# A change to a kernel

A Trainium2 kernel in Tile for eight cores. Each change is traced through the code before it is run; then its result is given, and at the end why.

## The inputs

From the reference program:

~~~python
kernel_name = 'mk_adj_ffn_d1_adj_r2_a2bb0b'
_drawn_inputs = setup_float32
def setup_float32(seed: int=0):
    np.random.seed(seed)
    _w = jnp.asarray
    def _rec_inputs():
        import jax
        import jax.numpy as jnp
        _gk = jax.random.key(0)
        x = -0.0002928 + 1 * jax.random.normal(jax.random.fold_in(_gk, 1), (2048, 256), jnp.float32)
        _w = (1.0 + jnp.arange(2048, dtype=jnp.float32)) ** (-0.5)
        _w = _w / _w.mean()
        _pij = jnp.clip(0.00195312 * _w[:, None] * _w[None, :], 0.0, 1.0)
        _a = jax.random.uniform(jax.random.fold_in(_gk, 2), (2048, 2048)) < _pij
        _a = jnp.logical_or(_a, jnp.eye(2048, dtype=bool))
        _af = _a.astype(jnp.float32)
        _af = _af * jax.random.uniform(jax.random.fold_in(_gk, 3), (2048, 2048), jnp.float32, 0.05, 1)
        adj = _af
        return (x, adj)
    x, adj = _rec_inputs()
    def _L0_gnn_setup():
        import jax, jax.numpy as jnp
        import numpy as np
        N = 4096
        DIN = 256
        DOUT = 256
        key = jax.random.key(0)
        k1, k2, k3 = jax.random.split(key, 3)
        x = jax.random.normal(k1, (N, DIN), dtype=jnp.float32)
        adj = jax.random.uniform(k2, (N, N), dtype=jnp.float32)
        W = jax.random.normal(k3, (DIN, DOUT), dtype=jnp.float32) * (1.0 / np.sqrt(DIN))
        b = jnp.zeros((DOUT,), dtype=jnp.float32)
        return {'x': x, 'adj': adj, 'W': W, 'b': b}
    _L0_gnn_all = _L0_gnn_setup()
    _L0_gnn_in = {k: v for k, v in _L0_gnn_all.items() if k in ('W', 'b')}
    del _L0_gnn_all
    def _L0_ffn_setup():
        import jax, jax.numpy as jnp
        import numpy as np
        TOP_K = 2
        key = jax.random.key(0)
        ks = jax.random.split(key, 4)
        B, S, D, H, E = (2, 2048, 256, 1024, 8)
        scale_in = 1.0 / np.sqrt(D)
        scale_h = 1.0 / np.sqrt(H)
        return {'x': jax.random.normal(ks[0], (B, S, D), dtype=jnp.float32), 'gate_w': jax.random.normal(ks[1], (D, E), dtype=jnp.float32) * scale_in, 'gate_b': jnp.zeros((E,), dtype=jnp.float32), 'w1': jax.random.normal(ks[2], (E, D, H), dtype=jnp.float32) * scale_in, 'b1': jnp.zeros((E, H), dtype=jnp.float32), 'w2': jax.random.normal(ks[3], (E, H, D), dtype=jnp.float32) * scale_h, 'b2': jnp.zeros((E, D), dtype=jnp.float32)}
    _L0_ffn_all = _L0_ffn_setup()
    _L0_ffn_in = {k: v for k, v in _L0_ffn_all.items() if k in ('gate_w', 'gate_b', 'w1', 'b1', 'w2', 'b2')}
    del _L0_ffn_all
    return {'x': x, 'adj': adj, 'L0_gnn_W': _L0_gnn_in['W'], 'L0_gnn_b': _L0_gnn_in['b'], 'L0_ffn_gate_w': _L0_ffn_in['gate_w'], 'L0_ffn_gate_b': _L0_ffn_in['gate_b'], 'L0_ffn_w1': _L0_ffn_in['w1'], 'L0_ffn_b1': _L0_ffn_in['b1'], 'L0_ffn_w2': _L0_ffn_in['w2'], 'L0_ffn_b2': _L0_ffn_in['b2']}
def setup_float32(seed=0):
    import zlib
    import numpy as np
    out = dict(_drawn_inputs(seed))
    spreads = {'L0_gnn_b': (0.0, 0.1),
     'L0_ffn_gate_b': (0.0, 0.1),
     'L0_ffn_b1': (0.0, 0.296),
     'L0_ffn_b2': (0.0, 0.1)}
    factors = {}
    for name, (base, spread) in spreads.items():
        noise = np.random.default_rng([zlib.crc32(name.encode()), seed]).standard_normal(out[name].shape)
        drawn = base * np.exp(spread * noise) if base else spread * noise
        out[name] = jnp.asarray(drawn.astype(out[name].dtype))
    for name, factor in factors.items():
        out[name] = (out[name] * factor).astype(out[name].dtype)
    return out
def setup_inputs():
    return {k: jnp.asarray(v).astype(jnp.bfloat16) for k, v in setup_float32(0).items()}
~~~

## The kernel

This version passes the check below.

~~~python
import contextlib
import types
import concourse.bass as bass
import concourse.tile as tile
from concourse import mybir
from concourse.libnrt import PhysicalAddress, get_dma_mask_from_physical, logical_to_physical_core_id
F32 = mybir.dt.float32
BF = mybir.dt.bfloat16
ALU = mybir.AluOpType
ACTF = mybir.ActivationFunctionType
ENG = mybir.EngineType
P = 128
EPS = 1e-5
C = 104
BIG = 512.0
def input_shard_spec():
    return {"adj": (("core_a", "core_b", "hbm"), None)}
def kernel(tc, ins, outs):
    nc = tc.nc
    x, adj = ins["x"], ins["adj"]
    W, bg = ins["L0_gnn_W"], ins["L0_gnn_b"]
    gw, gb = ins["L0_ffn_gate_w"], ins["L0_ffn_gate_b"]
    w1, b1, w2, b2 = ins["L0_ffn_w1"], ins["L0_ffn_b1"], ins["L0_ffn_w2"], ins["L0_ffn_b2"]
    out = outs[0]
    groups = [list(range(8))]
    pid = nc.scalar.partition_id()
    def after(dma, inst):
        tc.add_manual_dep(dma.ins, inst.ins.name,
                          mybir.DependencyInfo(mybir.DependencyClass.Sync, mybir.DependencyReason.DATA),
                          reason="bulk load behind the exchange")
    def later(inst, first):
        tc.add_manual_dep(inst.ins, first.ins.name,
                          mybir.DependencyInfo(mybir.DependencyClass.NoSync, mybir.DependencyReason.DATA),
                          reason="issue order")
    with tc.sbuf_pool(name="const", bufs=1) as cp, tc.sbuf_pool(name="work", bufs=1) as wp, \
         tc.sbuf_pool(name="rot", bufs=2) as rp, tc.psum_pool(name="ps", bufs=1) as pp:
        def big(shape, dt, name):
            return pp.tile(shape, dt, name=name, tag="w", bufs=3)
        def small(shape, dt, name):
            return pp.tile(shape, dt, name=name, tag="s", bufs=1)
        with tc.manual_schedule(engines={ENG.PE, ENG.DVE, ENG.Activation}):
            cuts = [0, 768, 1280, 1792, 2048]
            adj_sb = [cp.tile([P, 2, cuts[k + 1] - cuts[k]], BF, name=f"adj_sb{k}") for k in range(4)]
            adj_v = adj[:, :].rearrange("(p c) j -> p c j", c=2)
            x_own = cp.tile([P, 2, 256], BF, name="x_own")
            xcuts = [0, 4, 6, 8]
            x_sb = [cp.tile([P, xcuts[k + 1] - xcuts[k], 2, 256], BF, name=f"x_sb{k}") for k in range(3)]
            W_sb = cp.tile([P, 2, 256], BF, name="W_sb")
            for k in range(4):
                nc.sync.dma_start(out=adj_sb[k][:], in_=adj_v[:, :, cuts[k]:cuts[k + 1]])
            nc.scalar.dma_start(out=x_own[:], in_=x[bass.ds(pid * 256, 256), :].rearrange("(p c) d -> p c d", c=2))
            x_v = x[:, :].rearrange("(r p c) d -> p r c d", r=8, c=2)
            w1_sb = cp.tile([P, 8, 2, 1024], BF, name="w1_sb")
            w2_sb = cp.tile([P, 8, 8, 256], BF, name="w2_sb")
            for k in range(3):
                if k == 2:
                    nc.sync.dma_start(out=W_sb[:], in_=W[:, :].rearrange("(c p) n -> p c n", p=P))
                x_load = nc.sync.dma_start(out=x_sb[k][:], in_=x_v[:, xcuts[k]:xcuts[k + 1]])
            idb = cp.tile([P, P], BF, name="idb")
            idf = cp.tile([P, P], F32, name="idf")
            tri = cp.tile([P, P], BF, name="tri")
            iota = cp.tile([P, C], F32, name="iota")
            ones_b = cp.tile([P, 256], BF, name="ones_b")
            eps_t = cp.tile([P, 1], F32, name="eps_t")
            junk = wp.tile([P, 4], F32, name="junk")
            own = cp.tile([P, 2, 256], BF, name="own")
            near = cp.tile([P, 2, 256], BF, name="near")
            far = [cp.tile([P, 6, 256], BF, name=f"far{c}") for c in range(2)]
            nc.vector.memset(ones_b[:], 1.0)
            nc.vector.memset(eps_t[:], EPS)
            bg_sb = cp.tile([P, 256], BF, name="bg_sb")
            b1_sb = cp.tile([P, P], BF, name="b1_sb")
            b2_sb = cp.tile([P, 256], BF, name="b2_sb")
            gate = cp.tile([P, 2, P], BF, name="gate")
            nc.vector.memset(bg_sb[:], 0.0)
            nc.vector.memset(b1_sb[:], 0.0)
            nc.vector.memset(b2_sb[:], 0.0)
            nc.vector.memset(gate[:], 0.0)
            nc.vector.memset(near[:], 0.0)
            for c in range(2):
                nc.vector.memset(far[c][:], 0.0)
            nc.scalar.activation(out=junk[:, 0:1], in_=eps_t[:], func=ACTF.Sqrt)
            nc.gpsimd.memset(idb[:], 0.0)
            nc.gpsimd.affine_select(out=idb[:], in_=idb[:], compare_op=ALU.not_equal, fill=1.0, base=0,
                                    pattern=[[-1, P]], channel_multiplier=1)
            nc.gpsimd.memset(idf[:], 0.0)
            nc.gpsimd.affine_select(out=idf[:], in_=idf[:], compare_op=ALU.not_equal, fill=1.0, base=0,
                                    pattern=[[-1, P]], channel_multiplier=1)
            nc.gpsimd.dma_start(out=bg_sb[0:1], in_=bg[:].unsqueeze(0))
            gw_sb = cp.tile([P, 2, 8], BF, name="gw_sb")
            nc.gpsimd.dma_start(out=gw_sb[:], in_=gw[:, :].rearrange("(c p) n -> p c n", p=P))
            gb_sb = cp.tile([P, 8], BF, name="gb_sb")
            nc.gpsimd.dma_start(out=gb_sb[:], in_=gb[:].partition_broadcast(P))
            nc.gpsimd.dma_start(out=b1_sb[0:64], in_=b1[:, :].rearrange("e (c p) -> (e c) p", p=P))
            nc.gpsimd.dma_start(out=b2_sb[0:8], in_=b2[:, :])
            mv = wp.tile([P, 2, 2], F32, name="mv")
            st = wp.tile([P, 2, 6], F32, name="st")
            rn = wp.tile([P, 3, 2], F32, name="rn")
            part = wp.tile([P, 2, 4], F32, name="part")
            sd = wp.tile([P, 2], F32, name="sd")
            junk3 = [[wp.tile([P, cuts[q + 1] - cuts[q]], BF, name=f"junk3_{c}{q}") for q in range(4)] for c in range(2)]
            rs = wp.tile([P, 2], F32, name="rs")
            junk2 = wp.tile([P, 768], BF, name="junk2")
            adjT = cp.tile([P, 16, 256], BF, name="adjT")
            warm = pp.tile([P, 512], F32, name="warm", tag="a0")
            nc.vector.memset(rn[:, 2], 1.0)
            def heat(n, into=None):
                for _ in range(n):
                    nc.tensor.matmul((into or warm)[:, 0:256], lhsT=ones_b[:, 0:P], rhs=ones_b[:], start=True, stop=True)
            tps = {}
            def flip(k0, n):
                for k in range(k0, k0 + n):
                    if k % 4 == 0:
                        tps[k // 4] = big([P, 4, 256], BF, "tp") if k < 12 else pp.tile([P, 4, 256], BF, name="tp", tag="y", bufs=2)
                    r, cj = k // 2, k % 2
                    q = max(i for i in range(4) if cuts[i] <= r * 256)
                    lo = r * 256 - cuts[q]
                    for ci in range(2):
                        nc.tensor.transpose(tps[k // 4][:, k % 4, ci * P:(ci + 1) * P], adj_sb[q][:, ci, lo + cj:lo + 256:2], idb[:])
            def rowsum(out, q, c):
                n = cuts[q + 1] - cuts[q]
                nc.vector.tensor_scalar(out=junk3[c][q][:], in0=adj_sb[q][:, c], scalar1=1.0, scalar2=0.0, op0=ALU.mult, op1=ALU.add,
                                        accum_out=out)
            def rowpart(q):
                n = cuts[q + 1] - cuts[q]
                rowsum(part[:, 0, q:q + 1], q, 0)
                nc.scalar.activation(out=junk2[:, 0:n], in_=adj_sb[q][:, 1], func=ACTF.Copy, accum_out=part[:, 1, q:q + 1])
            heat(13)
            flip(0, 6)
            rowpart(0)
            flip(6, 4)
            rowpart(1)
            for c in range(2):
                nc.vector.bn_stats(out=st[:, c], in_=x_own[:, c])
            for c in range(2):
                nc.vector.bn_aggr(out=mv[:, c], in_=st[:, c])
            flip(10, 4)
            rowpart(2)
            nc.scalar.activation(out=sd[:], in_=mv[:, :, 1], func=ACTF.Sqrt, bias=eps_t[:])
            flip(14, 2)
            for c in range(2):
                rowsum(part[:, c, 3:4], 3, c)
            nc.vector.tensor_reduce(out=rs[:], in_=part[:], axis=mybir.AxisListType.X, op=ALU.add)
            nc.vector.reciprocal(rn[:, 0], sd[:])
            posm = wp.tile([P, 2], F32, name="posm")
            pre = wp.tile([P, 2], F32, name="pre")
            sq = wp.tile([P, 2], F32, name="sq")
            dinv = wp.tile([P, 2], F32, name="dinv")
            rnm = wp.tile([P, 3, 2], F32, name="rnm")
            scal = wp.tile([P, 3, 2], F32, name="scal")
            nc.vector.tensor_scalar(out=pre[:], in0=rs[:], scalar1=1.2e-38, scalar2=None, op0=ALU.max)
            nc.vector.scalar_tensor_tensor(out=rn[:, 1], in0=mv[:, :, 0], scalar=-1.0, in1=rn[:, 0], op0=ALU.mult, op1=ALU.mult)
            nc.scalar.copy(adjT[:, 0:2], tps[0][:, 0:2])
            nc.scalar.activation(out=sq[:], in_=pre[:], func=ACTF.Sqrt)
            nc.scalar.copy(adjT[:, 2:4], tps[0][:, 2:4])
            nc.scalar.copy(adjT[:, 4:6], tps[1][:, 0:2])
            nc.vector.tensor_scalar(out=posm[:], in0=rs[:], scalar1=0.0, scalar2=None, op0=ALU.is_gt)
            nc.vector.tensor_tensor(out=rnm[:], in0=rn[:], in1=posm[:].unsqueeze(1).broadcast_to([P, 3, 2]), op=ALU.mult)
            nc.vector.reciprocal(dinv[:], sq[:])
            ready = nc.vector.tensor_tensor(out=scal[:], in0=rnm[:], in1=dinv[:].unsqueeze(1).broadcast_to([P, 3, 2]), op=ALU.mult)
            after(x_load, ready)
            for kind, e in [(k, e) for e in range(6) for k in "12"] + [("1", 6), ("1", 7), ("2", 6), ("2", 7)]:
                if kind == "1":
                    w_load = nc.sync.dma_start(out=w1_sb[:, e], in_=w1[e].rearrange("(c p) h -> p c h", p=P))
                else:
                    w_load = nc.sync.dma_start(out=w2_sb[:, e], in_=w2[e].rearrange("(c p) d -> p c d", p=P))
                later(w_load, x_load)
            ab = wp.tile([P, 8, 2, 2], F32, name="ab")
            with tc.collective(replica_groups=groups, shared_outs=[ab[:]], sems=1) as cc:
                cc.remote_dma_broadcast_einops(ab[:].rearrange("p r k c -> p r (k c)"), scal[:, 0:2].rearrange("p k c -> p (k c)"),
                                               remote_sem=cc.sems[0], repeat="R p f -> S p R f")
                cc.wait_inc(cc.sems[0], 16, acquire=[ab[:]])
            nc.gpsimd.memset(tri[:], 1.0)
            nc.gpsimd.affine_select(out=tri[:], in_=tri[:], compare_op=ALU.is_gt, fill=0.0, base=0,
                                    pattern=[[1, P]], channel_multiplier=-1)
            nc.gpsimd.affine_select(out=tri[:], in_=tri[:], compare_op=ALU.not_equal, fill=-BIG, base=0,
                                    pattern=[[-1, P]], channel_multiplier=1)
            nc.gpsimd.iota(iota[:], pattern=[[1, C]], base=-int(BIG), channel_multiplier=0,
                                 allow_small_or_imprecise_dtypes=True)
            heat(9)
            sT_ps = small([6, P], F32, "sT_ps")
            nc.tensor.transpose(sT_ps[:], scal[:].rearrange("p k c -> p (k c)"), idf[:])
            u_ps = [pp.tile([P, 256], F32, name="u_ps", tag="y", bufs=2) for _ in range(2)]
            def seed(ci):
                nc.tensor.matmul(u_ps[ci][:], lhsT=idb[:], rhs=x_own[:, ci], start=True, stop=False)
                nc.tensor.matmul(u_ps[ci][:], lhsT=ones_b[:, 0:P], rhs=bg_sb[:], start=False, stop=False)
            seed(0)
            heat(1)
            mine = wp.tile([6, P], F32, name="mine")
            nc.scalar.copy(mine[:], sT_ps[:])
            nc.scalar.copy(adjT[:, 6:8], tps[1][:, 2:4])
            dB = cp.tile([P, 2, P], F32, name="dB")
            dB_ps = small([P, 2, P], F32, "dB_ps")
            for ci in range(2):
                nc.tensor.matmul(dB_ps[:, ci], lhsT=idf[0:6, 4 + ci:5 + ci].broadcast_to([6, P]), rhs=mine[:], start=True, stop=True)
            nc.vector.tensor_copy(adjT[:, 8:12], tps[2][:])
            nc.vector.tensor_copy(adjT[:, 12:14], tps[3][:, 0:2])
            xs = cp.tile([P, 16, 256], BF, name="xs")
            sup = [[pp.tile([P, P], F32, name=f"supA{dc}", tag=f"a{dc}") for dc in range(2)],
                   [big([P, P], F32, f"supB{dc}") for dc in range(2)]]
            second = iter(range(16))
            def prop(ci, k, dcs=(0, 1)):
                for dc in dcs:
                    nc.tensor.matmul(sup[ci][dc][:], lhsT=xs[:, k, dc * P:(dc + 1) * P], rhs=adjT[:, k, ci * P:(ci + 1) * P],
                                     start=(k == 0), stop=(k == 15))
            for k in range(16):
                r, c = k // 2, k % 2
                q = max(i for i in range(3) if xcuts[i] <= r)
                a_, b_ = ab[:, r, 0, c:c + 1], ab[:, r, 1, c:c + 1]
                if k % 3 == 2:
                    nc.scalar.activation(out=xs[:, k], in_=x_sb[q][:, r - xcuts[q], c], func=ACTF.Identity, scale=a_, bias=b_)
                else:
                    nc.vector.tensor_scalar(out=xs[:, k], in0=x_sb[q][:, r - xcuts[q], c], scalar1=a_, scalar2=b_,
                                                     op0=ALU.mult, op1=ALU.add)
                if k == 1:
                    nc.vector.tensor_copy(adjT[:, 14:16], tps[3][:, 2:4])
                if k == 2:
                    nc.scalar.copy(dB[:], dB_ps[:])
                prop(0, k)
                for _ in range({2: 2, 3: 1, 6: 1, 9: 1, 12: 1}.get(k, 0)):
                    prop(1, next(second))
            warm2 = big([P, 256], F32, "warm2")
            supT = wp.tile([P, 2, 2, P], BF, name="supT")
            x1b = wp.tile([P, 2, 256], BF, name="x1b")
            mv2 = wp.tile([P, 2, 2], F32, name="mv2")
            st2 = wp.tile([P, 2, 6], F32, name="st2")
            x1T = wp.tile([P, 2, 2, P], BF, name="x1T")
            gmean = wp.tile([P, 8], F32, name="gmean")
            gcf = wp.tile([P, 2, 8], F32, name="gcf")
            ghl = wp.tile([P, 2, 2, 8], BF, name="ghl")
            std = wp.tile([P, 2], F32, name="std")
            r2 = wp.tile([P, 2], F32, name="r2")
            nmr = wp.tile([P, 1], F32, name="nmr")
            hr2 = wp.tile([P, 2], F32, name="hr2")
            lg = wp.tile([P, 2, 8], F32, name="lg")
            m8 = wp.tile([P, 2, 8], F32, name="m8")
            selb = wp.tile([P, 2, 8], BF, name="selb")
            hb = wp.tile([P, 2, 256], BF, name="hb")
            nm = wp.tile([P, 2], F32, name="nm")
            th = wp.tile([P, 2, 8], F32, name="th")
            def scaled(ci):
                for dc in range(2):
                    nc.vector.tensor_tensor(out=supT[:, ci, dc], in0=sup[ci][dc][:], in1=dB[:, ci], op=ALU.mult)
            def update(ci):
                for dc in range(2):
                    nc.tensor.matmul(u_ps[ci][:], lhsT=supT[:, ci, dc], rhs=W_sb[:, dc], start=False, stop=(dc == 1))
                nc.vector.tensor_tensor(out=x1b[:, ci], in0=u_ps[ci][:], in1=x_own[:, ci], op=ALU.max)
            def flipped(ci, ps):
                for dc in range(2):
                    nc.tensor.transpose(ps[:, dc], x1b[:, ci, dc * P:(dc + 1) * P], idb[:])
                nc.scalar.copy(x1T[:, ci], ps[:])
            def stats(ci):
                nc.vector.bn_aggr(out=mv2[:, ci], in_=st2[:, ci])
                nc.scalar.activation(out=std[:, ci:ci + 1], in_=mv2[:, ci, 1:2], func=ACTF.Sqrt, bias=eps_t[:])
            def logits(ci, ps):
                for n, (hl, dc) in enumerate([(0, 0), (0, 1), (1, 0), (1, 1)]):
                    nc.tensor.matmul(ps[:], lhsT=x1T[:, ci, dc], rhs=ghl[:, hl, dc], start=(n == 0), stop=(n == 3))
            def best(ci, ps):
                nc.vector.scalar_tensor_tensor(out=lg[:, ci], in0=gb_sb[:], scalar=std[:, ci:ci + 1], in1=ps[:],
                                               op0=ALU.mult, op1=ALU.add)
                nc.vector.max(out=m8[:, ci], in_=lg[:, ci])
            gsum_ps = small([P, 8], F32, "gsum_ps")
            for dc in range(2):
                nc.tensor.matmul(gsum_ps[:], lhsT=ones_b[:, 0:P], rhs=gw_sb[:, dc], start=(dc == 0), stop=(dc == 1))
            nc.scalar.mul(gmean[:], gsum_ps[:], -1.0 / 256)
            nc.gpsimd.tensor_tensor(out=gcf[:], in0=gw_sb[:], in1=gmean[:].unsqueeze(1).broadcast_to([P, 2, 8]), op=ALU.add)
            nc.gpsimd.tensor_copy(ghl[:, 0], gcf[:])
            nc.gpsimd.tensor_tensor(out=ghl[:, 1], in0=gcf[:], in1=ghl[:, 0], op=ALU.subtract)
            scaled(0)
            for _ in range(4):
                prop(1, next(second))
            update(0)
            rest = list(second)
            for dc in range(2):
                for k in rest:
                    prop(1, k, (dc,))
            scaled(1)
            nc.vector.bn_stats(out=st2[:, 0], in_=x1b[:, 0])
            seed(1)
            flipped(0, small([P, 2, P], BF, "x1T0_ps"))
            b1T_ps = pp.tile([P, P], BF, name="b1T_ps", tag="y", bufs=2)
            nc.tensor.transpose(b1T_ps[:], b1_sb[:], idb[:])
            update(1)
            stats(0)
            nc.vector.bn_stats(out=st2[:, 1], in_=x1b[:, 1])
            lg0_ps = small([P, 8], F32, "lg0_ps")
            logits(0, lg0_ps)
            b1T = cp.tile([P, 64], F32, name="b1T")
            acc = [pp.tile([P, 256], F32, name=f"acc{ci}", tag=f"a{ci}") for ci in range(2)]
            nc.tensor.matmul(acc[0][:], lhsT=idb[:], rhs=x1b[:, 0], start=True, stop=False)
            heat(2, into=warm2)
            flipped(1, big([P, 2, P], BF, "x1T1_ps"))
            stats(1)
            best(0, lg0_ps)
            nc.vector.reciprocal(r2[:, 0:1], std[:, 0:1])
            nc.tensor.matmul(acc[1][:], lhsT=idb[:], rhs=x1b[:, 1], start=True, stop=False)
            heat(2, into=warm2)
            lg1_ps = big([P, 8], F32, "lg1_ps")
            logits(1, lg1_ps)
            heat(7, into=warm2)
            nc.vector.scalar_tensor_tensor(out=nmr[:], in0=mv2[:, 0, 0:1], scalar=-1.0, in1=r2[:, 0:1], op0=ALU.mult, op1=ALU.mult)
            nc.scalar.activation(out=hb[:, 0], in_=x1b[:, 0], func=ACTF.Identity, scale=r2[:, 0:1], bias=nmr[:])
            best(1, lg1_ps)
            nc.vector.tensor_tensor(out=selb[:], in0=lg[:], in1=m8[:, :, 1:2].broadcast_to([P, 2, 8]), op=ALU.is_ge)
            nc.vector.reciprocal(r2[:, 1:2], std[:, 1:2])
            rk_ps = small([P, 3, 8], F32, "rk_ps")
            nc.tensor.matmul(rk_ps[:, 0], lhsT=tri[:], rhs=selb[:, 0], start=True, stop=True)
            nc.tensor.matmul(rk_ps[:, 1], lhsT=ones_b[:, 0:P], rhs=selb[:, 0], start=True, stop=False)
            nc.tensor.matmul(rk_ps[:, 1], lhsT=tri[:], rhs=selb[:, 1], start=False, stop=True)
            for ci in range(2):
                nc.tensor.matmul(rk_ps[:, 2], lhsT=ones_b[:, 0:P], rhs=selb[:, ci], start=(ci == 0), stop=(ci == 1))
            nc.vector.tensor_scalar(out=hb[:, 1], in0=x1b[:, 1], scalar1=mv2[:, 1, 0:1], scalar2=r2[:, 1:2],
                                    op0=ALU.subtract, op1=ALU.mult)
            nc.scalar.activation(out=junk[:, 1:2], in_=eps_t[:], func=ACTF.Gelu)
            heat(2, into=warm2)
            nc.scalar.copy(b1T[:], b1T_ps[:, 0:64])
            nc.gpsimd.tensor_scalar(out=hr2[:], in0=r2[:], scalar1=0.5, scalar2=None, op0=ALU.mult)
            gT = wp.tile([P, 2, P], BF, name="gT")
            def experts(tag, slots, gater):
                return types.SimpleNamespace(tag=tag, slots=slots, gater=gater, iota=iota, Pm={}, Pg={}, xd={}, g1s={}, ygs={},
                                             PT=cp.tile([slots, 8, 2, P], BF, name=f"{tag}PT"))
            m = experts("", C, nc.gpsimd)
            def onehot(e0, e1):
                n = e1 - e0
                pm = cp.tile([P, 2, n, m.slots], BF, name=f"{m.tag}Pm{e0}")
                for e in range(e0, e1):
                    m.Pm[e] = (pm, e - e0)
                nc.vector.tensor_tensor(out=pm[:], in0=rk_sb[:, 0:2, e0:e1].unsqueeze(3).broadcast_to([P, 2, n, m.slots]),
                                        in1=m.iota[:].unsqueeze(1).unsqueeze(1).broadcast_to([P, 2, n, m.slots]), op=ALU.is_equal)
            def dispatch(e0, e1, dve):
                n = e1 - e0
                xd_ps = big([P, 2, n, m.slots], F32, "xd_ps") if e0 > 1 and e1 != 4 else pp.tile([P, 2, n, m.slots], F32, name="xd_ps", tag="y", bufs=2)
                for dc in range(2):
                    for ci in range(2):
                        nc.tensor.matmul(xd_ps[:, dc], lhsT=hb[:, ci, dc * P:(dc + 1) * P], rhs=m.Pm[e0][0][:, ci],
                                         start=(ci == 0), stop=(ci == 1))
                xg = cp.tile([P, 2, n, m.slots], BF, name=f"{m.tag}xd{e0}")
                for e in range(e0, e1):
                    m.xd[e] = (xg, e - e0)
                if dve:
                    nc.vector.tensor_copy(xg[:], xd_ps[:])
                else:
                    nc.scalar.copy(xg[:], xd_ps[:])
            def half1(e, hp):
                if hp == 0:
                    m.g1s[e] = rp.tile([P, 8, m.slots], BF, name=m.tag + "g1", bufs=4)
                h_ps = big([P, 4, m.slots], F32, "h_ps")
                for hh in range(4):
                    hc = 4 * hp + hh
                    for dc in range(2):
                        nc.tensor.matmul(h_ps[:, hh], lhsT=w1_sb[:, e, dc, hc * P:(hc + 1) * P],
                                         rhs=m.xd[e][0][:, dc, m.xd[e][1]], start=(dc == 0), stop=(dc == 1))
                hpre = rp.tile([P, 4, m.slots], F32, name=m.tag + "hpre", bufs=3)
                nc.vector.tensor_tensor(out=hpre[:], in0=h_ps[:],
                                        in1=b1T[:, e * 8 + 4 * hp:e * 8 + 4 * hp + 4].unsqueeze(2).broadcast_to([P, 4, m.slots]),
                                        op=ALU.add)
                nc.scalar.activation(out=m.g1s[e][:, 4 * hp:4 * hp + 4], in_=hpre[:], func=ACTF.Gelu)
            def layer1(e):
                half1(e, 0)
                half1(e, 1)
            def rows(e):
                y_ps = pp.tile([m.slots, 256], F32, name="y_ps", tag="y", bufs=2)
                for hc in range(8):
                    nc.tensor.matmul(y_ps[:], lhsT=m.g1s[e][:, hc], rhs=w2_sb[:, e, hc], start=(hc == 0), stop=(hc == 7))
                return y_ps
            def evac(e, y_ps, dve=True):
                yg = m.ygs[e] = rp.tile([m.slots, 256], BF, name=m.tag + "yg", bufs=3)
                if dve:
                    nc.vector.tensor_copy(yg[:], y_ps[:])
                else:
                    nc.scalar.copy(yg[:], y_ps[:])
            def gated(e0, e1):
                pg = cp.tile([P, 2, e1 - e0, m.slots], BF, name=f"{m.tag}Pg{e0}")
                for e in range(e0, e1):
                    m.Pg[e] = (pg, e - e0)
                m.gater.tensor_tensor(out=pg[:], in0=m.Pm[e0][0][:], in1=gate[:, :, e0:e1].unsqueeze(3).broadcast_to([P, 2, e1 - e0, m.slots]),
                                       op=ALU.mult)
            def combine(e):
                for ci in range(2):
                    nc.tensor.matmul(acc[ci][:], lhsT=m.PT[:, e, ci], rhs=m.ygs[e][:], start=False, stop=False)
            def slots(e0):
                PT_ps = big([m.slots, 4, 2, P], BF, "PT_ps")
                for e in range(4):
                    for ci in range(2):
                        nc.tensor.transpose(PT_ps[:, e, ci], m.Pg[e0 + e][0][:, ci, m.Pg[e0 + e][1]], idb[:])
                nc.vector.tensor_copy(m.PT[:, e0:e0 + 4], PT_ps[:])
            rk_sb = rk_ps
            den = wp.tile([P, 2, 8], F32, name="den")
            rec = wp.tile([P, 2, 8], F32, name="rec")
            top = wp.tile([P, 1], F32, name="top")
            topi = wp.tile([P, 1], mybir.dt.int32, name="topi")
            ex = wp.tile([P, 2, 8], F32, name="ex")
            sm = wp.tile([P, 2], F32, name="sm")
            rsm = wp.tile([P, 2], F32, name="rsm")
            onehot(0, 1)
            onehot(1, 2)
            onehot(2, 3)
            dispatch(0, 1, True)
            nc.vector.scalar_tensor_tensor(out=nm[:], in0=m8[:, :, 0], scalar=-0.5, in1=r2[:], op0=ALU.mult, op1=ALU.mult)
            dispatch(1, 2, False)
            for ci in range(2):
                nc.scalar.activation(out=th[:, ci], in_=lg[:, ci], func=ACTF.Tanh, bias=nm[:, ci:ci + 1],
                                     scale=hr2[:, ci:ci + 1])
            onehot(3, 4)
            dispatch(2, 3, True)
            half1(0, 0)
            nc.vector.tensor_reduce(out=top[:], in_=rk_ps[:, 2], axis=mybir.AxisListType.X, op=ALU.max)
            half1(0, 1)
            nc.vector.tensor_copy(topi[:], top[:])
            nc.vector.tensor_scalar(out=den[:], in0=th[:], scalar1=-1.0, scalar2=1.0, op0=ALU.mult, op1=ALU.add)
            nc.vector.reciprocal(rec[:], den[:])
            nc.vector.scalar_tensor_tensor(out=ex[:], in0=th[:], scalar=1.0, in1=rec[:], op0=ALU.add, op1=ALU.mult)
            dispatch(3, 4, False)
            half1(1, 0)
            nc.vector.tensor_reduce(out=sm[:], in_=ex[:], axis=mybir.AxisListType.X, op=ALU.add)
            half1(1, 1)
            nc.vector.reciprocal(rsm[:], sm[:])
            onehot(4, 6)
            for ci in range(2):
                nc.vector.scalar_tensor_tensor(out=gate[:, ci, 0:8], in0=ex[:, ci], scalar=rsm[:, ci:ci + 1], in1=selb[:, ci],
                                               op0=ALU.mult, op1=ALU.mult)
            gated(0, 1)
            gated(1, 2)
            gated(2, 3)
            gated(3, 4)
            gated(4, 6)
            y0 = rows(0)
            half1(2, 0)
            half1(2, 1)
            evac(0, y0, dve=False)
            y1 = rows(1)
            layer1(3)
            onehot(6, 8)
            gated(6, 8)
            dispatch(4, 6, False)
            evac(1, y1, dve=False)
            slots(0)
            y2 = rows(2)
            dispatch(6, 8, False)
            combine(0)
            evac(2, y2, dve=False)
            combine(1)
            gT_ps = big([P, 2, P], BF, "gT_ps")
            for ci in range(2):
                nc.tensor.transpose(gT_ps[:, ci], gate[:, ci], idb[:])
            nc.vector.tensor_copy(gT[:], gT_ps[:])
            slots(4)
            for e in range(4, 8):
                if e < 7:
                    layer1(e)
                if e == 6:
                    half1(7, 0)
                evac(e - 1, rows(e - 1))
                if e == 6:
                    half1(7, 1)
                combine(e - 2)
                if e == 6:
                    most = nc.values_load(topi[0:1, 0:1], engines=(ENG.PE, ENG.DVE, ENG.Activation),
                                          skip_runtime_bounds_check_because="compared only")
            def finish():
                yl = rp.tile([C, 2, P], BF, name="yl", bufs=1)
                yl_ps = [pp.tile([C, P], F32, name="yl_ps", tag="y", bufs=2) for _ in range(2)]
                for dh in range(2):
                    for hc in range(8):
                        nc.tensor.matmul(yl_ps[dh][:], lhsT=m.g1s[7][:, hc], rhs=w2_sb[:, 7, hc, dh * P:(dh + 1) * P], start=(hc == 0), stop=(hc == 7))
                    if dh == 0:
                        nc.vector.tensor_copy(yl[:, 0], yl_ps[0][:])
                    else:
                        nc.scalar.copy(yl[:, 1], yl_ps[1][:])
                combine(6)
                for ci in range(2):
                    nc.tensor.matmul(acc[ci][:], lhsT=gT[:, ci], rhs=b2_sb[:], start=False, stop=False)
                for ci in range(2):
                    for dh in range(2):
                        nc.tensor.matmul(acc[ci][:, dh * P:(dh + 1) * P], lhsT=m.PT[:, 7, ci], rhs=yl[:, dh], start=False, stop=(dh == 1))
                nc.scalar.copy(own[:, 0], acc[0][:])
                nc.vector.tensor_copy(own[:, 1], acc[1][:])
            with tc.If(most <= C, preferred_fallthrough_block=True) as fits:
                finish()
            with fits.Else():
                first_pass, lo, width = m, C, 32
                while lo < 256:
                    with (tc.If(most > lo) if lo > C else contextlib.nullcontext()):
                        m = experts(f"o{width}", width, nc.vector)
                        m.iota = cp.tile([P, width], F32, name=f"iota{width}")
                        nc.vector.tensor_scalar(out=m.iota[:], in0=iota[:, 0:width],
                                                scalar1=float(lo), scalar2=None, op0=ALU.add)
                        for e in range(0, 8, 2):
                            onehot(e, e + 2)
                            gated(e, e + 2)
                            dispatch(e, e + 2, e % 4 == 0)
                        slots(0)
                        slots(4)
                        for e in range(8):
                            layer1(e)
                            evac(e, rows(e))
                            if e > 0:
                                combine(e - 1)
                        combine(7)
                    lo += width
                    width = min(C, 256 - lo)
                m = first_pass
                finish()
            pieces = [(0, 2), (2, 4), (4, 6)]
            with tc.collective(replica_groups=groups, shared_outs=[near[:], far[0][:], far[1][:]], sems=7) as cc:
                for arm in tc.SwitchCoreId([ENG.Pool]):
                    me = arm.pa.phys
                    rank = arm.logical % 8
                    base = arm.logical - rank
                    phys = [logical_to_physical_core_id(base + r, arm.node_id_4) for r in range(8)]
                    assert phys[rank] == me
                    masks = [get_dma_mask_from_physical(p, phys[0]) for p in phys]
                    engines = [bin(m).count("1") for m in masks]
                    dst = PhysicalAddress.from_phys(phys[0], node_id=arm.pa.node_id)
                    to = dict(pid=dst.pnc, routing_id=dst.rid, dma_engine_mask=masks[rank])
                    if rank == 1:
                        cc.remote_dma(near[:], own[:], remote_sem=cc.sems[6], **to)
                    elif rank > 1:
                        n = (rank - 2) // 2
                        for c in range(2):
                            cc.remote_dma(far[c][:, rank - 2], own[:, c], remote_sem=cc.sems[3 * c + n], **to)
                    else:
                        cc.wait_entry_barrier(synchronizes=[])
                        cc.wait_inc(cc.sems[6], engines[1], acquire=[near[:]])
                        for c in range(2):
                            for n, (lo, hi) in enumerate(pieces):
                                cc.wait_inc(cc.sems[3 * c + n], sum(engines[lo + 2:hi + 2]), acquire=[far[c][:, lo:hi]])
            out_v = out[:, :].rearrange("(r p c) d -> p r c d", r=8, c=2)
            nc.sync.dma_start(out=out_v[:, 0], in_=own[:])
            nc.scalar.dma_start(out=out_v[:, 1], in_=near[:])
            for c in range(2):
                for n, (lo, hi) in enumerate(pieces):
                    eng = nc.sync if (3 * c + n) % 2 == 0 else nc.scalar
                    eng.dma_start(out=out_v[:, lo + 2:hi + 2, c], in_=far[c][:, lo:hi])
~~~

## The check

Each version is built for the chip and then run in the instruction-level simulator with its race detector on. The run must end, and the outputs must be finite and agree with the reference within bounds. A version can fail by a data race, a semaphore race, a deadlock, NaN or inf, wrong values, a read of memory that it has not written, or a refusal by the build. The simulator fills memory that was never written with NaN and refuses most reads of bytes that still belong to an earlier tile. Tile gives a tile its slot at its first write; tiles of one tag take their slots in the order in which the code first writes them, while other ready work may be reordered; a deadlock over slots is found when the kernel is built.

## Change 1, to the kernel above

~~~diff
--- before.py
+++ after.py
@@ -180,24 +180,24 @@
             heat(9)
             sT_ps = small([6, P], F32, "sT_ps")
             nc.tensor.transpose(sT_ps[:], scal[:].rearrange("p k c -> p (k c)"), idf[:])
-            u_ps = [pp.tile([P, 256], F32, name="u_ps", tag="y", bufs=2) for _ in range(2)]
+            sup = [[None] * 2, [big([P, P], F32, f"supB{dc}") for dc in range(2)]]
+            u_ps = [pp.tile([P, 256], F32, name="u_ps0", tag="y", bufs=2), big([P, 256], F32, "u_ps1")]
             def seed(ci):
                 nc.tensor.matmul(u_ps[ci][:], lhsT=idb[:], rhs=x_own[:, ci], start=True, stop=False)
                 nc.tensor.matmul(u_ps[ci][:], lhsT=ones_b[:, 0:P], rhs=bg_sb[:], start=False, stop=False)
             seed(0)
-            heat(1)
             mine = wp.tile([6, P], F32, name="mine")
             nc.scalar.copy(mine[:], sT_ps[:])
             nc.scalar.copy(adjT[:, 6:8], tps[1][:, 2:4])
             dB = cp.tile([P, 2, P], F32, name="dB")
+            seed(1)
             dB_ps = small([P, 2, P], F32, "dB_ps")
             for ci in range(2):
                 nc.tensor.matmul(dB_ps[:, ci], lhsT=idf[0:6, 4 + ci:5 + ci].broadcast_to([6, P]), rhs=mine[:], start=True, stop=True)
             nc.vector.tensor_copy(adjT[:, 8:12], tps[2][:])
             nc.vector.tensor_copy(adjT[:, 12:14], tps[3][:, 0:2])
             xs = cp.tile([P, 16, 256], BF, name="xs")
-            sup = [[pp.tile([P, P], F32, name=f"supA{dc}", tag=f"a{dc}") for dc in range(2)],
-                   [big([P, P], F32, f"supB{dc}") for dc in range(2)]]
+            sup[0] = [pp.tile([P, P], F32, name=f"supA{dc}", tag=f"a{dc}") for dc in range(2)]
             second = iter(range(16))
             def prop(ci, k, dcs=(0, 1)):
                 for dc in dcs:
@@ -219,7 +219,7 @@
                 prop(0, k)
                 for _ in range({2: 2, 3: 1, 6: 1, 9: 1, 12: 1}.get(k, 0)):
                     prop(1, next(second))
-            warm2 = big([P, 256], F32, "warm2")
+            warm2 = pp.tile([P, 256], F32, name="warm2", tag="y", bufs=2)
             supT = wp.tile([P, 2, 2, P], BF, name="supT")
             x1b = wp.tile([P, 2, 256], BF, name="x1b")
             mv2 = wp.tile([P, 2, 2], F32, name="mv2")
@@ -241,9 +241,10 @@
             def scaled(ci):
                 for dc in range(2):
                     nc.vector.tensor_tensor(out=supT[:, ci, dc], in0=sup[ci][dc][:], in1=dB[:, ci], op=ALU.mult)
-            def update(ci):
-                for dc in range(2):
+            def update(ci, dcs):
+                for dc in dcs:
                     nc.tensor.matmul(u_ps[ci][:], lhsT=supT[:, ci, dc], rhs=W_sb[:, dc], start=False, stop=(dc == 1))
+            def updated(ci):
                 nc.vector.tensor_tensor(out=x1b[:, ci], in0=u_ps[ci][:], in1=x_own[:, ci], op=ALU.max)
             def flipped(ci, ps):
                 for dc in range(2):
@@ -255,10 +256,6 @@
             def logits(ci, ps):
                 for n, (hl, dc) in enumerate([(0, 0), (0, 1), (1, 0), (1, 1)]):
                     nc.tensor.matmul(ps[:], lhsT=x1T[:, ci, dc], rhs=ghl[:, hl, dc], start=(n == 0), stop=(n == 3))
-            def best(ci, ps):
-                nc.vector.scalar_tensor_tensor(out=lg[:, ci], in0=gb_sb[:], scalar=std[:, ci:ci + 1], in1=ps[:],
-                                               op0=ALU.mult, op1=ALU.add)
-                nc.vector.max(out=m8[:, ci], in_=lg[:, ci])
             gsum_ps = small([P, 8], F32, "gsum_ps")
             for dc in range(2):
                 nc.tensor.matmul(gsum_ps[:], lhsT=ones_b[:, 0:P], rhs=gw_sb[:, dc], start=(dc == 0), stop=(dc == 1))
@@ -267,42 +264,43 @@
             nc.gpsimd.tensor_copy(ghl[:, 0], gcf[:])
             nc.gpsimd.tensor_tensor(out=ghl[:, 1], in0=gcf[:], in1=ghl[:, 0], op=ALU.subtract)
             scaled(0)
-            for _ in range(4):
-                prop(1, next(second))
-            update(0)
             rest = list(second)
             for dc in range(2):
                 for k in rest:
                     prop(1, k, (dc,))
             scaled(1)
-            nc.vector.bn_stats(out=st2[:, 0], in_=x1b[:, 0])
-            seed(1)
-            flipped(0, small([P, 2, P], BF, "x1T0_ps"))
+            update(0, (0, 1))
+            updated(0)
+            update(1, (0, 1))
             b1T_ps = pp.tile([P, P], BF, name="b1T_ps", tag="y", bufs=2)
             nc.tensor.transpose(b1T_ps[:], b1_sb[:], idb[:])
-            update(1)
-            stats(0)
-            nc.vector.bn_stats(out=st2[:, 1], in_=x1b[:, 1])
-            lg0_ps = small([P, 8], F32, "lg0_ps")
-            logits(0, lg0_ps)
-            b1T = cp.tile([P, 64], F32, name="b1T")
+            heat(1, into=warm2)
+            updated(1)
+            flipped(0, small([P, 2, P], BF, "x1T0_ps"))
+            for ci in range(2):
+                nc.vector.bn_stats(out=st2[:, ci], in_=x1b[:, ci])
             acc = [pp.tile([P, 256], F32, name=f"acc{ci}", tag=f"a{ci}") for ci in range(2)]
             nc.tensor.matmul(acc[0][:], lhsT=idb[:], rhs=x1b[:, 0], start=True, stop=False)
-            heat(2, into=warm2)
             flipped(1, big([P, 2, P], BF, "x1T1_ps"))
-            stats(1)
-            best(0, lg0_ps)
-            nc.vector.reciprocal(r2[:, 0:1], std[:, 0:1])
+            lg_ps = [small([P, 8], F32, "lg0_ps"), big([P, 8], F32, "lg1_ps")]
+            logits(0, lg_ps[0])
             nc.tensor.matmul(acc[1][:], lhsT=idb[:], rhs=x1b[:, 1], start=True, stop=False)
             heat(2, into=warm2)
-            lg1_ps = big([P, 8], F32, "lg1_ps")
-            logits(1, lg1_ps)
+            stats(0)
+            stats(1)
+            logits(1, lg_ps[1])
             heat(7, into=warm2)
+            b1T = cp.tile([P, 64], F32, name="b1T")
+            nc.scalar.copy(b1T[:], b1T_ps[:, 0:64])
+            for ci in range(2):
+                nc.vector.scalar_tensor_tensor(out=lg[:, ci], in0=gb_sb[:], scalar=std[:, ci:ci + 1], in1=lg_ps[ci][:],
+                                               op0=ALU.mult, op1=ALU.add)
+            for ci in range(2):
+                nc.vector.max(out=m8[:, ci], in_=lg[:, ci])
+            nc.vector.reciprocal(r2[:], std[:])
+            nc.vector.tensor_tensor(out=selb[:], in0=lg[:], in1=m8[:, :, 1:2].broadcast_to([P, 2, 8]), op=ALU.is_ge)
             nc.vector.scalar_tensor_tensor(out=nmr[:], in0=mv2[:, 0, 0:1], scalar=-1.0, in1=r2[:, 0:1], op0=ALU.mult, op1=ALU.mult)
             nc.scalar.activation(out=hb[:, 0], in_=x1b[:, 0], func=ACTF.Identity, scale=r2[:, 0:1], bias=nmr[:])
-            best(1, lg1_ps)
-            nc.vector.tensor_tensor(out=selb[:], in0=lg[:], in1=m8[:, :, 1:2].broadcast_to([P, 2, 8]), op=ALU.is_ge)
-            nc.vector.reciprocal(r2[:, 1:2], std[:, 1:2])
             rk_ps = small([P, 3, 8], F32, "rk_ps")
             nc.tensor.matmul(rk_ps[:, 0], lhsT=tri[:], rhs=selb[:, 0], start=True, stop=True)
             nc.tensor.matmul(rk_ps[:, 1], lhsT=ones_b[:, 0:P], rhs=selb[:, 0], start=True, stop=False)
@@ -313,7 +311,6 @@
                                     op0=ALU.subtract, op1=ALU.mult)
             nc.scalar.activation(out=junk[:, 1:2], in_=eps_t[:], func=ACTF.Gelu)
             heat(2, into=warm2)
-            nc.scalar.copy(b1T[:], b1T_ps[:, 0:64])
             nc.gpsimd.tensor_scalar(out=hr2[:], in0=r2[:], scalar1=0.5, scalar2=None, op0=ALU.mult)
             gT = wp.tile([P, 2, P], BF, name="gT")
             def experts(tag, slots, gater):
~~~

### Trace

1. Hunks in order.
 - Hunk 1: the `supB` tiles are created earlier. `u_ps[1]` moves from tag `y` to tag `w` (3 banks). One `heat(1)` goes. `seed(1)` moves up before the `dB_ps` matmuls. `sup[0]` is filled later (tags `a0`, `a1`).
 - Hunk 2: `warm2` moves from `w` to `y` (2 banks).
 - Hunk 3: `update` takes `dcs`, and its max moves to `updated`.
 - Hunk 4: `best` goes.
 - Hunk 5: reorders the second chunk's propagation, updates, statistics, logits and selection. The `b1T` copy moves up.
 - Hunk 6: the old `b1T` copy goes.

2. Bank budget. Tags are `w` 3, `s` 1, `a0` 1, `a1` 1, `y` 2, in total 8 banks of 2 KiB. No tag or `bufs` value is added. `[P, 256]` F32 is 1 KiB, which fits one bank. No SBUF tile is added.

3. Tag `w`, by first write. `tp` for k = 0, 4, 8 fill three slots (`k < 12`); k = 12 goes to `y`. The `supB` tiles are now created before `u_ps1`, but creation gives no slot. The fourth first write is `seed(1)` into `u_ps1`. Is a slot free then? tp0 is read by `nc.scalar.copy(adjT[:, 0:2], tps[0][:, 0:2])` and the copy of `[:, 2:4]`, both earlier in the code. Those copies depend only on transposes that PE issued long before, so `seed(1)` finds the slot of tp0.

4. The next `w` writes are supB0 and supB1, in `prop(1, 0)` at loop k = 2. tp1 ends with `nc.scalar.copy(adjT[:, 6:8], tps[1][:, 2:4])`. tp2 ends with `nc.vector.tensor_copy(adjT[:, 8:12], tps[2][:])`. Both precede the loop and need nothing from the later PE stream. Would `seed(1)` hang if it needed tp2, whose reader is coded after it? It is the fourth tile and tp0 is free, so that case does not arise under first-write slots.

5. `w` after that: x1T1_ps in `flipped(1, ...)`, then lg1_ps in `logits(1, lg_ps[1])`. supB0 and supB1 end at `scaled(1)`; u_ps1 ends at `updated(1)`. Both stand before `flipped(1)`. `scaled(1)` waits only on the `prop(1, ...)` matmuls, `updated(1)` only on `update(1, (0, 1))`, all earlier on PE. Then `xd_ps` of `dispatch(2, 3)` takes the third slot. The number of `w` tiles before the experts is 8 in both versions (u_ps1 replaces warm2).

6. Tag `y`: tp3, u_ps0, then b1T_ps, then warm2. tp3 ends with the k == 1 copy `adjT[:, 14:16]`, well before `nc.tensor.transpose(b1T_ps[:], ...)`. warm2 is first written by `heat(1, into=warm2)`, and needs u_ps0 released. Its reader is in `updated(0)`, coded above. Cycle? PE at heat(1) waits for DVE `updated(0)`. DVE there waits for `update(0)`, ahead on PE, and for its own `scaled(1)`, fed by earlier PE work. The chain ends.

7. Next in `y`: `dispatch(0, 1)` needs b1T_ps free. Its reader, `nc.scalar.copy(b1T[:], b1T_ps[:, 0:64])`, now stands earlier, on ACT after the two square roots. `dispatch(1, 2)` needs warm2 finished; the last write is the `heat(2, into=warm2)` after the Gelu line, before the dispatches, and no line writes warm2 later. Both writers are PE, whose matmuls the Trainium skill says start and complete in program order.

8. Tag `s` order: sT_ps, dB_ps, gsum_ps, x1T0_ps, lg0_ps, rk_ps, as before. dB_ps waits for `mine`; gsum_ps for the dB copy at k == 2; x1T0_ps for `nc.scalar.mul(gmean...)`; lg0_ps for the x1T copy in `flipped(0)`; rk_ps for the DVE read of `lg_ps[0]`. Every reader is coded before the next tile's first write.

9. Tags `a0` and `a1`: warm is last written by `heat(9)`, since the removed `heat(1)` was the one after it. supA0 is first written in `prop(0, 0)`, after `sup[0]` was assigned, so `None` is never indexed. acc[0] and acc[1] follow `scaled(0)`.

10. Accumulation. Could the longer open group of u_ps1 be broken by another start? The Trainium skill's PSUM page says a start clears the whole 2 KiB bank on the quadrants written. u_ps1 has its bank alone from `seed(1)` until `updated(1)`; supB0 and supB1 are in the two other `w` banks. `seed` has `start=True` on its first matmul only, `update` has `start=False`, stop at dc = 1. Each `seed` still runs once: 0, then 1.

11. Loop count of `second`. Trips: k = 2 takes 0, 1; k = 3 takes 2; k = 6 takes 3; k = 9 takes 4; k = 12 takes 5. `rest` is then 6 to 15, ten values. For dc = 0 all ten, then dc = 1 all ten. Start fires at k = 0 for both dcs, stop at 15. No k is lost or repeated, so the sums keep all 16 terms in the same order.

12. New order after `scaled(1)`, reads against writes. `update(0)` reads `supT[:, 0]`, written by `scaled(0)`. `bn_stats` for both ci reads x1b after both `updated` calls. `stats(0)`, `stats(1)` fill mv2 and std. lg reads gb_sb, std and lg_ps; `max` reads lg; `reciprocal(r2[:], std[:])` covers both columns; selb reads lg and m8; nmr reads r2[:, 0:1]; hb reads nmr. `hr2` and `nm` come later. Nothing is read ahead of its writer.

13. Engine queues together. PE: update0, update1, b1T, heat1, flip0, acc0, flip1, logits0, acc1, heat, logits1, heat, rk. ACT: x1T0 copy, x1T1 copy, sqrt0, sqrt1, b1T copy, hb0, Gelu. DVE: updated0, updated1, bn_stats twice, bn_aggr twice, lg twice, max twice, and on. ACT's sqrt waits for bn_aggr, which needs only x1b. DVE's lg needs sqrt and logits; logits needs x1T copies ahead of the sqrts. No loop.

14. Operand rules: each DVE instruction reads one PSUM tensor (`in1=lg_ps[ci][:]` beside gb_sb; `u_ps` beside x_own). b1T_ps is bf16 with a bf16 input, as a transpose requires. Names: `best`, `lg0_ps`, `lg1_ps` have no remaining use; every call of `update` passes `dcs`; `b1T` is created before `half1` reads it.

15. Could heat1 into u_ps0's old bank collide with the DVE read there? Slot reuse makes it wait on the release after `updated(0)`. b1T_ps lies in the other `y` bank.

16. Weighing. No fault was found. The riskiest new access is `seed(1)` into a `w` slot while `supB` is already created and tp2 unread; it closes by first-write slots and the ACT copy of `tps[0][:, 2:4]`. The next is `heat(1, into=warm2)`, closed by `updated(0)` above it. The forecast is a pass.

Verdict before the run: it passes the check (chance of passing: 91 in 100).

### Result

The version passed the check.

## Why change 1 passed

A near version read memory that it had not written, or went out of bounds:

~~~text
concourse.bass_interp.WorkerFailure: Worker process crashed during simulation: 1 (exit code 1), 2 (exit code 1), 3 (exit code 1), 4 (exit code 1), 5 (exit code 1), 6 (exit code 1), 7 (exit code 1), 8 (exit code 1)
Worker 1 raised RuntimeError: Attempt to read data for sbuf tensor supT_390 (id: 57) accessed memory that's uninitialized
(The other workers' errors are in this exception's `raised`, and on stderr.)
~~~

From that version to this one:

~~~diff
--- before.py
+++ after.py
@@ -269,9 +269,8 @@
                 for k in rest:
                     prop(1, k, (dc,))
+            scaled(1)
             update(0, (0, 1))
-            update(1, (0,))
-            scaled(1)
             updated(0)
-            update(1, (1,))
+            update(1, (0, 1))
             b1T_ps = pp.tile([P, P], BF, name="b1T_ps", tag="y", bufs=2)
             nc.tensor.transpose(b1T_ps[:], b1_sb[:], idb[:])
~~~

The pass rests on the order of `supT`. `scaled(1)` writes `supT[:, 1, dc]` for both dc on DVE, and `update(1, (0, 1))` uses both halves as `lhsT` on PE. Change 1 places `scaled(1)` ahead of both `update` calls, so each read of `supT[:, 1]` has a writer earlier in the code, which Tile can turn into a wait. `supT[:, 0]` has had its writer, `scaled(0)`, further up.

The near version put `update(1, (0,))` before `scaled(1)`. Its matmul read `supT[:, 1, 0]` when no printed line had yet written it. Tile takes read-after-write dependencies from the order of the code, so the later write is no producer for that read. The message names `supT_390` as uninitialized and gives no instruction; the diff leaves this read as the one without an earlier writer. `update(0, (0, 1))` reads only `supT[:, 0]`.

Deciding rule: a tile's bytes need a writer earlier in the code than the matmul that reads them. It comes from Tile's dependency tracking and the message. The original kernel kept it too, with `scaled(1)` before `update(1)`.

The relocated PSUM tiles hold as well: `seed(1)` takes a `w` slot whose ACT readers precede it, and `warm2` waits for `updated(0)`.

On a chip. No chip run of this version is shown, and a pass in the simulator leaves that open.

The trace in hindsight. The forecast was right. Step 12 decided it, but incompletely: it matches `update(0)` with `scaled(0)`, then says "Nothing is read ahead of its writer" without pairing `update(1, (0, 1))` with `scaled(1)`, the place where the near version broke. Step 16 ranks the `seed(1)` slot as riskiest and omits that pair.

Step 3 is false in "depend only on transposes": on ACT the copy of `[:, 2:4]` also queues behind the `sq` square root, which needs DVE's `pre`. That chain needs no later PE work, so the conclusion holds. Step 5 is too narrow in the same way in "waits only on the `prop(1, ...)` matmuls": `scaled(1)` also reads `dB`, which ACT copies from `dB_ps` at k == 2. That copy needs no later PE work, so its conclusion holds too.

The counts hold on recount: 8 `w` tiles before the experts in each version, and ten values in `rest`. The result settles the slot doubts of steps 3 to 7 for the build and the simulator.

To carry over. When matmuls are regrouped around the vector operations that feed them, pair each slice a matmul reads with the line that writes it, and check that this line stands earlier in the code, for every index and each split half.
